# A change to a kernel

A Trainium2 kernel in raw Bass. Each change is traced through the code before it is run; then its result is given, and at the end why.

## The inputs

From the reference program:

~~~python
kernel_name = 'mk_flamingo_gated_d1_seqx_r2_9fb81b'
~~~

The reference program's inputs, by name, type and shape:

~~~text
x: float32 [4, 1024, 1024]
ctx_512: float32 [4, 1024, 256]
mask_SxS2_bk1: bool [1024, 1024]
mask_BxS2_bf0: bool [4, 1024]
g_xattn: float32 [1]
g_ffn: float32 [1]
L0_xattn_Wq: float32 [256, 256]
L0_xattn_bq: float32 [256]
L0_xattn_Wk: float32 [256, 256]
L0_xattn_bk: float32 [256]
L0_ffn_gate_w: float32 [64, 1024]
L0_ffn_wg: float32 [64, 1024, 384]
L0_ffn_wu: float32 [64, 1024, 384]
L0_ffn_wd: float32 [64, 384, 1024]
~~~

## The kernel

This version passes the check below. Parts that the changes do not touch are left out, as marked.

~~~python
from contextlib import ExitStack
import numpy as np
import concourse.bass as bass
from concourse import mybir
P = 128
ALU = mybir.AluOpType
ACT = mybir.ActivationFunctionType
F32 = mybir.dt.float32
BF16 = mybir.dt.bfloat16
F16 = mybir.dt.float16
I32 = mybir.dt.int32
U32 = mybir.dt.uint32
# ... lines 13 to 15 left out
CAP = 256
TOPK = 8
class Chain:
    def __init__(self, eng, sem):
        self.eng, self.sem, self.base, self.n = eng, sem, 0, 0
    def mark(self, ins):
        ins.then_inc(self.sem, 1)
        self.n += 1
        return self.base + self.n
    def wait(self, value):
        self.eng.wait_ge(self.sem, value)
    def link(self, ins):
        self.wait(self.mark(ins))
    def enter(self, passes_before, per_pass):
        self.start = self.base + self.n
        self.base, self.n = self.start + passes_before * per_pass, 0
    def leave(self, passes, per_pass):
        assert self.n == per_pass, (self.n, per_pass)
        self.base, self.n = self.start + passes * per_pass, 0
def flamingo_moe(nc, x, ctxT, mask, kpm, g_x, g_f, wqT, bqT, wkT, bkT, gwT, wg, wu, wd, out):
    B, CP, CC, S = ctxT.shape
    T, H = x.shape
    E, _, KH, I = wg.shape
    MI = I // P
    TB = S // P
    NH = 512
    D = CC * P
    QS = 4
    QH = H // QS
    QW = QH + E
    NB = QH // 32
    NG = CAP // 32
    N = B * TB
    BIG = 65536.0
    KEY0 = BIG * E
    MID = 2048.0
    ROWS = T + CAP
    assert CP == P and KH * P == H == S and CAP == 2 * P and MI * P == I
    assert QS * 32 == P and NB == KH
    h_rows = nc.dram_tensor("h_rows", [ROWS * QS, QW], F32, kind="Internal").ap()
    h_whole = h_rows.rearrange("(t q) c -> t q c", q=QS)
    with ExitStack() as ctx:
        def sem(name):
            return ctx.enter_context(nc.semaphore(name))
        def sb(name, shape, dt, where=ctx):
            return where.enter_context(nc.sbuf_tensor(name, shape, dt))
        raw_g = [sb(f"raw_g{u}", [P, KH, I], F32) for u in range(2)]
        raw_u = [sb(f"raw_u{u}", [P, KH, I], F32) for u in range(2)]
        raw_d = sb("raw_d", [P, MI, H], F32)
        ident = sb("ident", [P, P], F32)
        table = sb("table", [P, 2, E], I32)
        piece_table = sb("piece_table", [P, NG, E], I32)
        a_mem = ExitStack()
        before = sb("before", [P, P], BF16, a_mem)
        ones = sb("ones", [P, P], BF16, a_mem)
        expert_no = sb("expert_no", [P, E], F32, a_mem)
        free_rows = sb("free_rows", [P, 2, E], F32, a_mem)
# ... lines 73 to 84 stand in the diff
        b_qk = sb("b_qk", [P, 2, CC], F32, a_mem)
        gw_sb = sb("gw_sb", [P, KH, E], F32, a_mem)
        mask_u8 = raw_g[1][:].rearrange("p k i -> p (k i)").bitcast(U8)[:, 0:TB * S].rearrange("p (j s) -> p j s", j=TB)
        mask_add = sb("mask_add", [P, TB, S], BF16, a_mem)
        kpm_u8 = sb("kpm_u8", [P, S], U8, a_mem)
        kpm_add = sb("kpm_add", [P, S], BF16, a_mem)
        both_add = sb("both_add", [P, 2, S], BF16, a_mem)
        ctx_sb = [sb(f"ctx_sb{i}", [P, CC, S], F32, a_mem) for i in range(2)]
        qk = [sb(f"qk{i}", [P, 2, CC, S], F32, a_mem) for i in range(2)]
        xb = [sb(f"xb{i}", [P, H], F32, a_mem) for i in range(4)]
        junk = [sb(f"junk{i}", [P, S], BF16, a_mem) for i in range(2)]
        zb = [sb(f"zb{i}", [P, S], F32, a_mem) for i in range(2)]
        hT = sb("hT", [P, KH, P], F32, a_mem)
        hrow = [sb(f"hrow{i}", [P, QS, QW], F32, a_mem) for i in range(4)]
        xsum = sb("xsum", [P, 4], F32, a_mem)
        nmean = sb("nmean", [P, 4], F32, a_mem)
        nmean1 = sb("nmean1", [P, 4], F32, a_mem)
        shift = sb("shift", [P, 1], F32, a_mem)
# ... lines 103 to 112 stand in the diff
        sel = [sb(f"sel{i}", [P, E], BF16, a_mem) for i in range(2)]
        taken = [sb(f"taken{i}", [P, E], BF16, a_mem) for i in range(2)]
        e8 = sb("e8", [P, TOPK], F32, a_mem)
# ... lines 116 to 122 stand in the diff
        a_mem.close()
        split_g = [sb(f"split_g{u}", [P, 2, KH, I], BF16) for u in range(2)]
        split_u = [sb(f"split_u{u}", [P, 2, KH, I], BF16) for u in range(2)]
        split_d = sb("split_d", [P, 2, MI, H], BF16)
        xg = [sb(f"xg{u}", [P, NG, QW], F32) for u in range(2)]
        xt = sb("xt", [P, KH, CAP], F32)
        xT = [sb(f"xT{u}", [P, KH, 2, CAP], BF16) for u in range(2)]
        g_idx = [sb(f"g_idx{u}", [P, NG], I32) for u in range(2)]
        s_idx = [sb(f"s_idx{u}", [P, 2], I32) for u in range(2)]
        wcol = [sb(f"wcol{u}", [P, 2], F32) for u in range(2)]
        sil = sb("sil", [P, MI, CAP], F32)
        prod = sb("prod", [P, MI, CAP], F32)
        act = [sb(f"act{u}", [P, 2, MI, CAP], BF16) for u in range(2)]
# ... lines 136 to 141 left out
        rows_cleared = sem("rows_cleared")
        ctx_loaded = [sem(f"ctx_loaded{i}") for i in range(2)]
        kpm_loaded = sem("kpm_loaded")
        kpm_used = sem("kpm_used")
        mask_used = sem("mask_used")
        w_loaded = sem("w_loaded")
        proj_done = sem("proj_done")
        proj_out = sem("proj_out")
        scores_done = sem("scores_done")
        scores_used = sem("scores_used")
        x_loaded = [sem(f"x_loaded{i}") for i in range(4)]
        x_summed = sem("x_summed")
        nmean_ready = sem("nmean_ready")
# ... lines 155 to 161 stand in the diff
        var_ready = sem("var_ready")
        norm_ready = sem("norm_ready")
        h_done = sem("h_done")
        hT_done = sem("hT_done")
        hT_out = sem("hT_out")
        logits_done = sem("logits_done")
        chosen = sem("chosen")
        pos_done = sem("pos_done")
        ew_done = sem("ew_done")
        routed = sem("routed")
# ... lines 172 to 177 stand in the diff
        table_made = sem("table_made")
        dve_chain = sem("dve_chain")
        pool_chain = sem("pool_chain")
        g_loaded = [sem(f"g_loaded{u}") for u in range(2)]
        u_loaded = [sem(f"u_loaded{u}") for u in range(2)]
        d_loaded = sem("d_loaded")
        g_high, g_low = sem("g_high"), sem("g_low")
        u_high, u_low = sem("u_high"), sem("u_low")
        d_high, d_low = sem("d_high"), sem("d_low")
        gathered = [sem(f"gathered{u}") for u in range(2)]
        wcol_ready = sem("wcol_ready")
# ... lines 189 to 192 left out
        gu_done = sem("gu_done")
        sil_done = sem("sil_done")
        act_ready = sem("act_ready")
        down_done = sem("down_done")
        down_out = sem("down_out")
        scattered = sem("scattered")
        CONSTS = 9
        SMALL = KH
        p_mem = ExitStack()
        ps = lambda name, shape, dt, where: where.enter_context(nc.psum_tensor(name, shape, dt))
        ps_s = ps("ps_s", [P, S], F32, p_mem)
# ... lines 204 to 210 stand in the diff
        ps_d = [ps(f"ps_d{i}", [P, NH], F32, ctx) for i in range(4)]
        block = ctx.enter_context(nc.Block())
        CHUNKS = [(1, 0, 0), (1, 0, 1), (1, 1, 0), (1, 1, 1), (0, 0, 0), (0, 1, 0), (0, 0, 1), (0, 1, 1)]
        def attention_done(eng):
            eng.wait_ge(routed, N)
            for i in range(4):
                eng.wait_ge(x1_stored[i], 16 * N // 4)
                eng.wait_ge(h_stored[i], 16 * N // 4)
            eng.wait_ge(table_made, 1)
        @block.sync
        def _(sp):
            def load_ctx(b):
                sp.dma_start(ctx_sb[b % 2][:], ctxT[b]).then_inc(ctx_loaded[b % 2], 16)
            def load_kpm(b):
                sp.dma_start(kpm_u8[:], kpm[b].partition_broadcast(P)).then_inc(kpm_loaded, 16)
            def load_x(g):
                sp.dma_start(xb[g % 4][:], x[g * P:(g + 1) * P, :]).then_inc(x_loaded[g % 4], 16)
            def load_expert(e, u):
                sp.dma_start(raw_g[u][:], wg[bass.ds(e, 1)].rearrange("e p k i -> p (e k) i")).then_inc(g_loaded[u], 16)
                sp.dma_start(raw_u[u][:], wu[bass.ds(e, 1)].rearrange("e p k i -> p (e k) i")).then_inc(u_loaded[u], 16)
            def load_down(e):
                sp.dma_start(raw_d[:], wd[bass.ds(e, 1)].rearrange("e p m h -> p (e m) h")).then_inc(d_loaded, 16)
            def store_h(g):
                sp.wait_ge(routed, g + 1)
                sp.dma_start(h_whole[g * P:(g + 1) * P], hrow[g % 4][:]).then_inc(h_stored[g % 4], 16)
            sp.dma_start(w_qk[:, 1], wkT).then_inc(w_loaded, 16)
            sp.dma_start(b_qk[:, 1], bkT).then_inc(w_loaded, 16)
            load_ctx(0)
            sp.dma_start(w_qk[:, 0], wqT).then_inc(w_loaded, 16)
            sp.dma_start(b_qk[:, 0], bqT).then_inc(w_loaded, 16)
            load_x(0)
            sp.dma_start(gates[:, 0:1], g_x.partition_broadcast(P)).then_inc(gates_loaded, 16)
            sp.dma_start(gates[:, 1:2], g_f.partition_broadcast(P)).then_inc(gates_loaded, 16)
            load_kpm(0)
            sp.dma_start(mask_u8, mask.rearrange("(j p) s -> p j s", p=P)).then_inc(mask_loaded, 16)
            load_x(1)
            for k in range(KH):
                r = slice(k % QS * 32, k % QS * 32 + 32)
                sp.dma_start(gw_sb[r, k // QS::2], gwT[:, k].rearrange("(q i) e -> i q e", i=32)).then_inc(small_loaded, 16)
# ... lines 250 to 252 left out
            sp.wait_ge(consts_made, CONSTS)
            for half in range(2):
                r = slice(T + half * P, T + (half + 1) * P)
                sp.dma_start(h_whole[r], hrow[3][:]).then_inc(rows_cleared, 16)
                sp.dma_start(out[r, :].rearrange("t (q c) -> t q c", q=QS), hrow[3][:, :, 0:QH]).then_inc(rows_cleared, 16)
            for g in range(N):
                b, j = g // TB, g % TB
                if 1 <= g < N - 3:
                    sp.wait_ge(x1_stored[(g - 1) % 4], 16 * ((g - 1) // 4 + 1))
                    sp.wait_ge(h_done, g)
                    load_x(g + 3)
                sp.wait_ge(x1_ready, g + 1)
# ... lines 265 to 277 stand in the diff
                if j == 0 and b < B - 1:
                    sp.wait_ge(kpm_used, b + 1)
                    load_kpm(b + 1)
            for g in (N - 2, N - 1):
                store_h(g)
            def expert(e, u, ahead):
                if ahead >= 1:
                    sp.wait_ge(d_low, 2 * e + 2)
                    load_down(e + 1)
                if ahead >= 2:
                    sp.wait_ge(g_low, 2 * e + 2)
                    sp.wait_ge(u_low, 2 * e + 2)
                    load_expert(e + 2, u)
            with sp.Fori(0, E // 2 - 1) as i:
# ... lines 292 to 294 left out
            sp.wait_ge(scattered, 32 * E)
        @block.tensor
        def _(pe):
            def project(b, i):
                which, o, n = CHUNKS[i]
                bank = ps_t[:, 0:NH // P].rearrange("p k t -> p (k t)") if b == 0 and i % 2 else ps_j[:]
                pe.wait_ge(ctx_loaded[b % 2], 16 * (b // 2 + 1))
                behind = 8 * b + i - (1 if b == 0 else 0)
                if behind > 0:
                    pe.wait_ge(proj_out, behind)
                for k in range(CC):
                    mm = pe.matmul(bank, w_qk[:, which, k, o * P:(o + 1) * P], ctx_sb[b % 2][:, k, n * NH:(n + 1) * NH],
                                   start=(k == 0), stop=(k == CC - 1))
                mm.then_inc(proj_done, 1)
            def scores(g):
                b, j = g // TB, g % TB
                pe.wait_ge(proj_out, 8 * b + (6 if j < TB // 2 else 8))
                if g:
                    pe.wait_ge(scores_used, g)
                for n in range(S // NH):
                    for k in range(CC):
                        mm = pe.matmul(ps_s[:, n * NH:(n + 1) * NH], qk[b % 2][:, 0, k, j * P:(j + 1) * P],
                                       qk[b % 2][:, 1, k, n * NH:(n + 1) * NH], start=(k == 0), stop=(k == CC - 1))
                mm.then_inc(scores_done, 1)
            def turn_h(g):
                pe.wait_ge(h_done, g + 1)
                if g:
                    pe.wait_ge(hT_out, g)
                for k in range(KH):
                    mm = pe.transpose(ps_t[:, k, :], hrow[g % 4][:, k // 2, k % 2 * P:(k % 2 + 1) * P], ident[:])
# ... lines 325 to 334 stand in the diff
                if g:
                    pe.wait_ge(routed, g)
                pe.matmul(ps_p[:], before[:], sel[g % 2][:], start=True, stop=False)
                pe.matmul(ps_p[:], ones[:], taken[g % 2][:], start=False, stop=True).then_inc(pos_done, 1)
# ... lines 339 to 350 stand in the diff
            scores(0)
            project(0, 6)
            scores(1)
            project(0, 7)
            pe.wait_ge(small_loaded, 16 * SMALL)
            pe.wait_ge(consts_made, CONSTS)
            for g in range(N + 3):
                if g + 2 < N:
                    scores(g + 2)
                if 1 <= g <= N:
# ... lines 361 to 368 stand in the diff
                    positions(g - 1)
                if g == N:
                    counts()
            PAIRS = ((0, 0), (0, 1), (1, 0))
            def gate_up(e, u, m, first=False):
                if not first:
                    pe.wait_ge(act_ready, MI * e - MI + m + 1)
                for t, w in ((0, split_g[u]), (1, split_u[u])):
                    if m == 0:
                        pe.wait_ge((g_low, u_low)[t], 2 * e + 2)
                    for k in range(KH):
                        if m == 0 and t == 0 and k % 2 == 0:
                            pe.wait_ge(xT_out, 4 * e + k // 2 + 1)
                        for wi, xi in PAIRS:
                            mm = pe.matmul(ps_gu[m][:, t, :], w[:, wi, k, m * P:(m + 1) * P], xT[u][:, k, xi, :],
                                           start=(k == 0 and (wi, xi) == (0, 0)),
                                           stop=(k == KH - 1 and (wi, xi) == (1, 0)))
                mm.then_inc(gu_done, 1)
            def down_part(u, n, ms):
                half, c = n // 2, n % 2
                for m in ms:
                    for wi, ai in PAIRS:
                        mm = pe.matmul(ps_d[n][:], act[u][:, ai, m, half * P:(half + 1) * P],
# ... lines 392 to 394 left out
                return mm
# ... lines 396 to 420 left out
        def _(s):
            s.wait_ge(w_loaded, 16 * 4)
            def project_out(b, i):
                which, o, n = CHUNKS[i]
                bank = ps_t[:, 0:NH // P].rearrange("p k t -> p (k t)") if b == 0 and i % 2 else ps_j[:]
                s.wait_ge(proj_done, 8 * b + i + 1)
                if b >= 2 and i == 0:
                    s.wait_ge(scores_done, (b - 1) * TB)
                s.activation(qk[b % 2][:, which, o, n * NH:(n + 1) * NH], bank, ACT.Identity,
                             bias=b_qk[:, which, o:o + 1]).then_inc(proj_out, 1)
            def x_sum(g):
# ... lines 432 to 436 left out
                s.activation(junk[0][:], xb[g % 4][:], ACT.Identity, accum_out=xsum[:, g % 4:g % 4 + 1]).then_inc(x_summed, 1)
            def x_square(g):
# ... lines 439 to 442 left out
                s.activation(junk[0][:], xb[g % 4][:], ACT.Square, bias=nmean[:, g % 4:g % 4 + 1],
                             accum_out=xssq[:, g % 4:g % 4 + 1]).then_inc(x_squared, 1)
            def x1_square(g):
                s.wait_ge(x1_ready, g + 1)
                s.wait_ge(nmean1_ready, g + 1)
                if g:
                    s.wait_ge(x1_squared, g)
                s.activation(junk[1][:], xb[g % 4][:], ACT.Square, bias=nmean1[:, g % 4:g % 4 + 1],
                             accum_out=x1ssq[:, g % 2:g % 2 + 1]).then_inc(x1_squared, 1)
            def softmax(g):
# ... lines 453 to 458 stand in the diff
                    s.wait_ge(logits_done, g)
                s.activation(hT[:], ps_t[:], ACT.Copy).then_inc(hT_out, 1)
            def expert_weights(g):
                u = g % 2
                s.wait_ge(chosen, g + 1)
# ... lines 464 to 470 stand in the diff
            s.activation(tanh_g[:], gates[:], ACT.Tanh).then_inc(tanh_ready, 1)
            for g in range(3):
                x_sum(g)
            x_square(0)
            x_square(1)
            project_out(0, 6)
            for g in range(N + 2):
                if g < N:
                    softmax(g)
                if g == 0:
                    project_out(0, 7)
                if 1 <= g <= N:
                    turned_out(g - 1)
                if g + 2 < N:
                    x_square(g + 2)
                if g < N:
# ... lines 487 to 496 stand in the diff
                if not first:
                    s.wait_ge(gu_done, MI * e - MI)
                ks = slice(part * KH // 2, (part + 1) * KH // 2)
                s.activation(split_g[u][:, 0, ks], raw_g[u][:, ks], ACT.Copy).then_inc(g_high, 1)
            def up_high(e, u, part, first=False):
                s.wait_ge(u_loaded[u], 8 * (e - u) + 16)
                if not first:
                    s.wait_ge(gu_done, MI * e - MI)
                ks = slice(part * KH // 2, (part + 1) * KH // 2)
                s.activation(split_u[u][:, 0, ks], raw_u[u][:, ks], ACT.Copy).then_inc(u_high, 1)
            def down_high(e, part, first=False):
                s.wait_ge(d_loaded, 16 * e + 16)
# ... lines 509 to 511 left out
                s.activation(split_d[:, 0, :, cs], raw_d[:, :, cs], ACT.Copy).then_inc(d_high, 1)
# ... lines 513 to 518 left out
            def weights(e, u):
                for q in range(QS):
                    r = slice(q * 32, (q + 1) * 32)
                    s.activation(wcol[u][r], xg[u][r, q::QS, bass.ds(e + QH, 1)].rearrange("p t e -> p (t e)"), ACT.Copy
                                 ).then_inc(wcol_ready, 1)
            def rows_out(e, u, first=False):
                s.wait_ge(wcol_ready, QS * e + QS)
                if not first:
                    s.wait_ge(scattered, 32 * e - 32)
                for n in range(4):
                    s.wait_ge(down_done, 4 * e + n + 1)
                    s.activation(ob[u][:, n // 2, n % 2 * NH:(n % 2 + 1) * NH], ps_d[n][:], ACT.Copy,
                                 scale=wcol[u][:, n // 2:n // 2 + 1]).then_inc(down_out, 1)
            def expert(e, u, first=False, last=False):
# ... lines 533 to 535 left out
                if not last:
# ... lines 537 to 539 left out
                if not last:
# ... lines 541 to 546 left out
                if not last:
# ... lines 548 to 566 left out
        def _(v):
            chain = Chain(v, dve_chain)
            def minus_mean(g):
                f = g % 4
                v.wait_ge(x_summed, g + 1)
                v.tensor_scalar(nmean[:, f:f + 1], xsum[:, f:f + 1], -1.0 / H, None, ALU.mult).then_inc(nmean_ready, 1)
                v.tensor_scalar(nmean1[:, f:f + 1], xsum[:, f:f + 1], -1.0 / H, shift[:], ALU.mult, ALU.add
                                ).then_inc(nmean1_ready, 1)
            def x_variance(g):
                v.wait_ge(x_squared, g + 1)
                return v.tensor_scalar(sc[g % 2][:, 7:8], xssq[:, g % 4:g % 4 + 1], D / H, D * LN_EPS, ALU.mult, ALU.add)
            def x1_variance(g):
                v.wait_ge(x1_squared, g + 1)
                return v.tensor_scalar(sc[g % 2][:, 6:7], x1ssq[:, g % 2:g % 2 + 1], 1.0 / H, LN_EPS, ALU.mult, ALU.add)
            def scaled_scores(g):
                v.wait_ge(nmean_ready, g + 1)
                v.wait_ge(scores_done, g + 1)
                v.scalar_tensor_tensor(zb[g % 2][:], xb[g % 4][:], nmean[:, g % 4:g % 4 + 1], ps_s[:], ALU.add,
# ... lines 585 to 598 stand in the diff
                chain.wait(t)
                v.scalar_tensor_tensor(c[:, 2:3], c[:, 3:4], -1.0, norm[u][:, 1:2], ALU.mult, ALU.mult
                                       ).then_inc(z_ready, 1)
            def route(g):
                u = g % 2
                v.wait_ge(pos_done, g + 1)
                t = chain.mark(v.scalar_tensor_tensor(q_[:], sel[u][:], -BIG, ps_p[:], ALU.mult, ALU.add))
# ... lines 606 to 612 stand in the diff
                yield
                chain.wait(t)
                t = chain.mark(v.tensor_scalar(where8[u][:], key8[:], -1.0, KEY0, ALU.mult, ALU.add))
                yield
                chain.wait(t)
                chain.mark(v.tensor_single_scalar(halves[:, 0], where8[u][:], 7, ALU.logical_shift_right))
                t = chain.mark(v.tensor_single_scalar(halves[:, 1], where8[u][:], 127, ALU.bitwise_and))
                yield
                chain.wait(t)
                v.tensor_copy(spot[u][:], halves[:]).then_inc(spots_ready, 1)
                yield
# ... lines 624 to 653 stand in the diff
                if g >= 1:
                    v.wait_ge(pos_done, g)
                t = chain.mark(v.tensor_scalar(sel[u][:], left[:], -3.0e38, None, ALU.is_le))
                yield
                chain.wait(t)
                v.tensor_tensor(taken[1 - u][:], taken[u][:], sel[u][:], ALU.add).then_inc(chosen, 1)
                yield
            v.wait_ge(mask_loaded, 16)
            for j in range(TB):
                v.tensor_scalar(mask_add[:, j], mask_u8[:, j], MASKED, None, ALU.mult).then_inc(mask_used, 1)
                if j == 0:
                    key_mask(0)
            chain.mark(v.memset(taken[0][:], 0.0))
            v.wait_ge(tanh_ready, 1)
            chain.link(v.tensor_scalar(shift[:], tanh_g[:, 0:1], -1.0 / H, None, ALU.mult))
            minus_mean(0)
            minus_mean(1)
            x_variance(0).then_inc(var_ready, 1)
# ... lines 672 to 678 stand in the diff
                places = route(g - 2) if g >= 2 else iter(())
                if g + 2 < N:
                    minus_mean(g + 2)
                if g + 1 < N:
                    if (g + 1) % TB == 0:
                        key_mask((g + 1) // TB)
                    scaled_scores(g + 1)
                next(places, None)
                v.wait_ge(exp_done, g + 1)
                t = chain.mark(v.reciprocal(c[:, 4:5], psum_p[:, u:u + 1]))
                next(places, None)
                chain.wait(t)
                t = chain.mark(v.tensor_tensor(c[:, 5:6], c[:, 4:5], tanh_g[:, 0:1], ALU.mult))
                next(places, None)
                chain.wait(t)
                v.wait_ge(x_squared, g + 1)
                v.scalar_tensor_tensor(xb[f][:], zb[u][:], c[:, 5:6], xb[f][:], ALU.mult, ALU.add).then_inc(x1_ready, 1)
# ... lines 696 to 708 stand in the diff
            for steps in (route(N - 2), choose(N - 1), route(N - 1)):
# ... lines 710 to 716 stand in the diff
            v.scalar_tensor_tensor(table[:], ps_w[:, 0], MID, fill[:], ALU.add, ALU.add).then_inc(table_made, 1)
            v.wait_ge(table_made, 1)
            for q in range(QS):
                for part in range(QS):
                    v.tensor_scalar(piece_table[q * 32:(q + 1) * 32, part::QS], table[part * 32:(part + 1) * 32],
                                    float(QS), float(q), ALU.mult, ALU.add).then_inc(pieces_made, 1)
            attention_done(v)
            def gate_low(e, u, part):
                v.wait_ge(g_high, 2 * e + part + 1)
                ks = slice(part * KH // 2, (part + 1) * KH // 2)
                v.tensor_tensor(split_g[u][:, 1, ks], raw_g[u][:, ks], split_g[u][:, 0, ks], ALU.subtract).then_inc(g_low, 1)
            def up_low(e, u, part):
                v.wait_ge(u_high, 2 * e + part + 1)
                ks = slice(part * KH // 2, (part + 1) * KH // 2)
                v.tensor_tensor(split_u[u][:, 1, ks], raw_u[u][:, ks], split_u[u][:, 0, ks], ALU.subtract).then_inc(u_low, 1)
            def down_low(e, part):
                v.wait_ge(d_high, 2 * e + part + 1)
                cs = slice(part * NH, (part + 1) * NH)
                v.tensor_tensor(split_d[:, 1, :, cs], raw_d[:, :, cs], split_d[:, 0, :, cs], ALU.subtract
                                ).then_inc(d_low, 1)
            def activate(e, u, m, first):
# ... lines 738 to 740 left out
                chain.link(v.tensor_tensor(prod[:, m], sil[:, m], ps_gu[m][:, 1], ALU.mult))
                chain.link(v.tensor_copy(act[u][:, 0, m], prod[:, m]))
# ... lines 743 to 753 left out
            def expert(e, u, first=False, last=False):
                if not last:
# ... lines 756 to 759 left out
                if not last:
# ... lines 761 to 763 left out
                if not last:
# ... lines 765 to 770 left out
                if not last:
                    gate_low(e + 1, 1 - u, 1)
                activate(e, u, 2, first)
                if not last:
# ... lines 775 to 791 left out
            expert(E - 2, 0)
            expert(E - 1, 1, False, True)
        @block.gpsimd
        def _(p):
            chain = Chain(p, pool_chain)
            p.memset(ones[:], 1.0).then_inc(consts_made, 1)
            p.memset(half_pow[:], -0.5).then_inc(consts_made, 1)
            p.memset(ident[:], 0.0)
            made = chain.mark(p.memset(before[:], 1.0))
            p.memset(hrow[3][:], 0.0).then_inc(consts_made, 1)
            p.iota(free_rows[:], pattern=[[1, 2], [0, E]], base=T, channel_multiplier=2,
# ... lines 803 to 809 stand in the diff
            chain.wait(made)
            p.affine_select(out=ident[:], in_=ident[:], compare_op=ALU.not_equal, fill=1.0, base=0,
# ... lines 812 to 823 stand in the diff
                if g >= 2:
# ... lines 825 to 851 stand in the diff
            last_row = p.alloc_register("last_row")
            p.reg_mov(last_row, ROWS - 1)
            last_piece = p.alloc_register("last_piece")
            p.reg_mov(last_piece, QS * ROWS - 1)
            def hold():
                p.reg_alu(last_row, last_row, ROWS - 1, op=ALU.min)
                p.reg_alu(last_piece, last_piece, QS * ROWS - 1, op=ALU.min)
            def gather(e, u):
                chain.link(p.tensor_copy(g_idx[u][:], piece_table[:, :, bass.ds(e, 1)].rearrange("p g e -> p (g e)")))
                hold()
                for g in range(NG):
# ... lines 863 to 867 left out
            def rows(e, u, first=False):
                if not first:
                    p.wait_ge(scattered, 32 * e - 32)
                chain.link(p.tensor_copy(s_idx[u][:], table[:, :, bass.ds(e, 1)].rearrange("p t e -> p (t e)")))
            def add_rows(e, u, first=False):
                if not first:
                    p.wait_ge(scattered, 32 * e)
                for half in range(2):
                    p.wait_ge(down_out, 4 * e + 2 * half + 2)
                    hold()
                    p.indirect_dma_start(
                        out=out, out_offset=bass.IndirectOffsetOnAxis(ap=s_idx[u][:, half:half + 1].bitcast(U32), axis=0),
                        in_=ob[u][:, half, :], in_offset=None, bounds_check=last_row, oob_is_err=True,
                        compute_op=ALU.add,
                    ).then_inc(scattered, 16)
            def expert(e, u, first=0, ahead=2):
                if ahead >= 2:
                    p.wait_ge(turned, 4 * e + 4)
                    p.wait_ge(wcol_ready, QS * e + QS)
# ... lines 887 to 902 left out
def kernel(**inputs):
# ... lines 904 to 906 left out
    B, S, H = a["x"].shape
    E, _, I = a["L0_ffn_wg"].shape
# ... lines 909 to 912 left out
    arrays = {
# ... lines 914 to 918 left out
        "wqT": tiles(a["L0_xattn_Wq"].T, 0), "bqT": tiles(a["L0_xattn_bq"], 0),
        "wkT": tiles(a["L0_xattn_Wk"].T, 0), "bkT": tiles(a["L0_xattn_bk"], 0),
        "gwT": tiles(a["L0_ffn_gate_w"].T, 0),
        "wg": tiles(a["L0_ffn_wg"], 1), "wu": tiles(a["L0_ffn_wu"], 1), "wd": tiles(a["L0_ffn_wd"], 1),
# ... lines 923 to 929 left out
    out = nc.dram_tensor("out", (B * S + CAP, H), F32, kind="ExternalOutput").ap()
# ... lines 931 to 933 left out
~~~

## The check

Each version is built for the chip and then run in the instruction-level simulator with its race detector on. The run must end, and the outputs must be finite and agree with the reference within bounds. A version can fail by a data race, a semaphore race, a deadlock, NaN or inf, wrong values, a read of memory that it has not written, or a refusal by the build. The simulator fills memory that was never written with NaN and refuses most reads of bytes that still belong to an earlier tile.

## Change 1, to the kernel above

~~~diff
--- before.py
+++ after.py
@@ -73,12 +73,11 @@
         empty = sb("empty", [P, 2, E], F32, a_mem)
         fill = sb("fill", [P, 2, E], F32, a_mem)
         token_no = sb("token_no", [P, N], F32, a_mem)
-        count_up = sb("count_up", [P, P], BF16, a_mem)
+        count_up = sb("count_up", [P, P, TOPK], BF16, a_mem)
         where8 = [sb(f"where8_{i}", [P, TOPK], I32, a_mem) for i in range(2)]
         halves = sb("halves", [P, 2, TOPK], I32, a_mem)
-        spot = [sb(f"spot{i}", [P, 2, TOPK], F32, a_mem) for i in range(2)]
-        at_row = [sb(f"at_row{i}", [P, TOPK, P], F16, a_mem) for i in range(2)]
-        at_col = [sb(f"at_col{i}", [P, TOPK, P], F16, a_mem) for i in range(2)]
+        spot = [sb(f"spot{i}", [P, 2, TOPK], BF16, a_mem) for i in range(2)]
+        at = [sb(f"at{i}", [P, 2, P, TOPK], F16, a_mem) for i in range(2)]
         gates = sb("gates", [P, 2], F32, a_mem)
         tanh_g = sb("tanh_g", [P, 2], F32, a_mem)
         w_qk = sb("w_qk", [P, 2, CC, D], F32, a_mem)
@@ -103,10 +102,10 @@
         xssq = sb("xssq", [P, 4], F32, a_mem)
         x1ssq = sb("x1ssq", [P, 2], F32, a_mem)
         sc = [sb(f"sc{i}", [P, 8], F32, a_mem) for i in range(2)]
+        nbias = [sb(f"nbias{i}", [P, 1], F32, a_mem) for i in range(2)]
         half_pow = sb("half_pow", [P, 2], F32, a_mem)
         norm = [sb(f"norm{i}", [P, 2], F32, a_mem) for i in range(2)]
         psum_p = sb("psum_p", [P, 2], F32, a_mem)
-        lg = [sb(f"lg{i}", [P, E], F32, a_mem) for i in range(2)]
         top = [sb(f"top{i}", [P, TOPK], F32, a_mem) for i in range(2)]
         ntop = [sb(f"ntop{i}", [P, 1], F32, a_mem) for i in range(2)]
         left = sb("left", [P, E], F32, a_mem)
@@ -116,7 +115,6 @@
         e8sum = [sb(f"e8sum{i}", [P, 1], F32, a_mem) for i in range(2)]
         ew = [sb(f"ew{i}", [P, E], F32, a_mem) for i in range(2)]
         q_ = sb("q_", [P, E], F32, a_mem)
-        fits = sb("fits", [P, E], F32, a_mem)
         key = sb("key", [P, E], F32, a_mem)
         key8 = sb("key8", [P, TOPK], F32, a_mem)
         r8 = sb("r8", [P, 2], F32, a_mem)
@@ -155,7 +153,7 @@
         nmean1_ready = sem("nmean1_ready")
         x_squared = sem("x_squared")
         x1_squared = sem("x1_squared")
-        both_made = sem("both_made")
+        nbias_ready = sem("nbias_ready")
         z_ready = sem("z_ready")
         exp_done = sem("exp_done")
         x1_ready = sem("x1_ready")
@@ -172,6 +170,7 @@
         x1_stored = [sem(f"x1_stored{i}") for i in range(4)]
         h_stored = [sem(f"h_stored{i}") for i in range(4)]
         spots_ready = sem("spots_ready")
+        one_hot = sem("one_hot")
         hot = sem("hot")
         placed = sem("placed")
         counted = sem("counted")
@@ -204,7 +203,7 @@
         ps_t = ps("ps_t", [P, KH, P], F32, p_mem)
         ps_j = ps("ps_j", [P, NH], F32, p_mem)
         ps_w = ps("ps_w", [P, NH // (2 * E), 2, E], F32, p_mem)
-        ps_l = ps("ps_l", [P, E], F32, p_mem)
+        ps_l = ps("ps_l", [P, 2, E], F32, p_mem)
         ps_p = ps("ps_p", [P, E], F32, p_mem)
         p_mem.close()
         ps_gu = [ps(f"ps_gu{m}", [P, 2, CAP], F32, ctx) for m in range(MI)]
@@ -265,13 +264,6 @@
                 sp.dma_start(out[g * P:(g + 1) * P, :], xb[g % 4][:]).then_inc(x1_stored[g % 4], 16)
                 if g >= 2:
                     store_h(g - 2)
-                if g == TB:
-                    load_expert(0, 0)
-                if g == TB + 2:
-                    load_down(0)
-                if g == TB + 4:
-                    sp.wait_ge(mask_used, TB)
-                    load_expert(1, 1)
                 if j == 0 and b < B - 2:
                     sp.wait_ge(proj_done, 8 * (b + 1))
                     load_ctx(b + 2)
@@ -325,10 +317,10 @@
                 mm.then_inc(hT_done, 1)
             def logits(g):
                 pe.wait_ge(hT_out, g + 1)
-                if g:
-                    pe.wait_ge(chosen, g)
+                if g >= 2:
+                    pe.wait_ge(ew_done, g - 1)
                 for k in range(KH):
-                    mm = pe.matmul(ps_l[:], hT[:, k, :], gw_sb[:, k, :], start=(k == 0), stop=(k == KH - 1))
+                    mm = pe.matmul(ps_l[:, g % 2], hT[:, k, :], gw_sb[:, k, :], start=(k == 0), stop=(k == KH - 1))
                 mm.then_inc(logits_done, 1)
             def positions(g):
                 pe.wait_ge(chosen, g + 1)
@@ -339,12 +331,13 @@
             def places(g):
                 pe.wait_ge(hot, g + 1)
                 for k in range(TOPK):
-                    mm = pe.matmul(ps_w[:, 0], at_row[g % 2][:, k], at_col[g % 2][:, k],
+                    mm = pe.matmul(ps_w[:, 0], at[g % 2][:, 0, :, k], at[g % 2][:, 1, :, k],
                                    start=(g == 0 and k == 0), stop=(g == N - 1 and k == TOPK - 1))
                 mm.then_inc(placed, 1)
             def counts():
                 pe.wait_ge(chosen, N)
-                pe.matmul(ps_l[:], ones[:], taken[N % 2][:], start=True, stop=True).then_inc(counted, 1)
+                pe.wait_ge(ew_done, N - 1)
+                pe.matmul(ps_l[:, N % 2], ones[:], taken[N % 2][:], start=True, stop=True).then_inc(counted, 1)
             pe.wait_ge(w_loaded, 16 * 4)
             for i in range(6):
                 project(0, i)
@@ -361,8 +354,9 @@
                     logits(g - 1)
                 if g >= 3:
                     places(g - 3)
-                if g + TB < N:
-                    project(g // TB + 1, g % TB)
+                for c in ((0, 1) if g == 0 else (g + 1,)):
+                    if c + TB < N:
+                        project(c // TB + 1, c % TB)
                 if g < N:
                     turn_h(g)
                 if 1 <= g <= N:
@@ -453,6 +447,16 @@
                 s.wait_ge(z_ready, g + 1)
                 s.activation(zb[g % 2][:], zb[g % 2][:], ACT.Exp, bias=sc[g % 2][:, 2:3], scale=norm[g % 2][:, 1:2],
                              accum_out=psum_p[:, g % 2:g % 2 + 1]).then_inc(exp_done, 1)
+            def normalize(g):
+                s.wait_ge(norm_ready, g + 3)
+                s.wait_ge(nbias_ready, g + 1)
+                if g == 3:
+                    s.wait_ge(rows_cleared, 16 * 4)
+                if g >= 4:
+                    s.wait_ge(h_stored[g % 4], 16 * (g // 4))
+                s.activation(hrow[g % 4][:, :, 0:QH].rearrange("p q (k i) -> p k q i", i=32),
+                             xb[g % 4][:].rearrange("p (k q i) -> p k q i", q=QS, i=32), ACT.Identity,
+                             bias=nbias[g % 2][:], scale=norm[g % 2][:, 0:1]).then_inc(h_done, 1)
             def turned_out(g):
                 s.wait_ge(hT_done, g + 1)
                 if g:
@@ -464,7 +468,10 @@
                 if g:
                     s.wait_ge(ew_done, g)
                 s.activation(e8[:], top[u][:], ACT.Exp, bias=ntop[u][:], accum_out=e8sum[u][:])
-                s.activation(ew[u][:], lg[u][:], ACT.Exp, bias=ntop[u][:]).then_inc(ew_done, 1)
+                s.activation(ew[u][:], ps_l[:, u], ACT.Exp, bias=ntop[u][:]).then_inc(ew_done, 1)
+            def first_weights(e):
+                s.dma_start(raw_g[e][:], wg[e]).then_inc(g_loaded[e], 16)
+                s.dma_start(raw_u[e][:], wu[e]).then_inc(u_loaded[e], 16)
             for i in range(6):
                 project_out(0, i)
             s.wait_ge(gates_loaded, 32)
@@ -487,10 +494,20 @@
                     x1_square(g)
                 if g >= 2:
                     expert_weights(g - 2)
-                if 1 <= g and g - 1 + TB < N:
-                    project_out((g - 1) // TB + 1, (g - 1) % TB)
+                for c in ((0, 1) if g == 0 else (g + 1,)):
+                    if c + TB < N:
+                        project_out(c // TB + 1, c % TB)
                 if g + 3 < N:
                     x_sum(g + 3)
+                if g < N:
+                    normalize(g)
+                if g == TB:
+                    first_weights(0)
+                if g == TB + 2:
+                    s.dma_start(raw_d[:], wd[0]).then_inc(d_loaded, 16)
+                if g == TB + 4:
+                    s.wait_ge(mask_used, TB)
+                    first_weights(1)
             attention_done(s)
             def gate_high(e, u, part, first=False):
                 s.wait_ge(g_loaded[u], 8 * (e - u) + 16)
@@ -585,14 +602,21 @@
                                        ALU.mult).then_inc(scores_used, 1)
             def key_mask(b):
                 v.wait_ge(kpm_loaded, 16 * (b + 1))
-                if b:
-                    v.wait_ge(both_made, b * TB)
                 v.tensor_scalar(kpm_add[:], kpm_u8[:], MASKED, None, ALU.mult).then_inc(kpm_used, 1)
-            def row_max(g):
+            def both(g):
+                v.wait_ge(kpm_used, g // TB + 1)
+                return chain.mark(v.tensor_tensor(both_add[:, g % 2], mask_add[:, g % TB], kpm_add[:], ALU.add))
+            def minus_mean1(g):
+                v.wait_ge(norm_ready, g + 3)
+                if g >= 2:
+                    v.wait_ge(h_done, g - 1)
+                v.tensor_tensor(nbias[g % 2][:], nmean1[:, g % 4:g % 4 + 1], norm[g % 2][:, 0:1], ALU.mult
+                                ).then_inc(nbias_ready, 1)
+            def row_max(g, both_at):
                 u = g % 2
                 c = sc[u]
                 v.wait_ge(scores_used, g + 1)
-                v.wait_ge(both_made, g + 1)
+                chain.wait(both_at)
                 t = chain.mark(v.tensor_tensor_reduce(zb[u][:], zb[u][:], both_add[:, u], 1.0, -3.0e38, ALU.add,
                                                       ALU.max, c[:, 3:4]))
                 v.wait_ge(norm_ready, g + 1)
@@ -606,7 +630,6 @@
                 yield
                 chain.wait(t)
                 t = chain.mark(v.scalar_tensor_tensor(key[:], q_[:], -float(E), expert_no[:], ALU.mult, ALU.subtract))
-                v.tensor_scalar(fits[:], q_[:], CAP - BIG, None, ALU.is_lt)
                 yield
                 chain.wait(t)
                 t = chain.mark(v.max(key8[:], key[:]))
@@ -624,30 +647,26 @@
                 v.wait_ge(spots_ready, g + 1)
                 if g >= 2:
                     v.wait_ge(placed, g - 1)
-                for k in range(TOPK):
-                    v.tensor_scalar(at_row[u][:, k], count_up[:], spot[u][:, 0, k:k + 1], None, ALU.is_equal)
-                    last = v.tensor_scalar(at_col[u][:, k], count_up[:], spot[u][:, 1, k:k + 1], token_no[:, g:g + 1],
-                                          ALU.is_equal, ALU.mult)
-                last.then_inc(hot, 1)
+                v.tensor_tensor(at[u][:], count_up[:].unsqueeze(1).to_broadcast([P, 2, P, TOPK]),
+                                spot[u][:].unsqueeze(2).to_broadcast([P, 2, P, TOPK]), ALU.is_equal).then_inc(one_hot, 1)
+                v.wait_ge(one_hot, g + 1)
+                v.tensor_scalar(at[u][:, 1], at[u][:, 1], token_no[:, g:g + 1], None, ALU.mult).then_inc(hot, 1)
                 yield
                 v.wait_ge(ew_done, g + 1)
                 chain.link(v.reciprocal(r8[:, 0:1], e8sum[u][:]))
                 chain.link(v.tensor_tensor(r8[:, 1:2], r8[:, 0:1], tanh_g[:, 1:2], ALU.mult))
-                v.scalar_tensor_tensor(hrow[g % 4][:, :, QH:QW], ew[u][:].unsqueeze(1).to_broadcast([P, QS, E]), r8[:, 1:2],
-                                       fits[:].unsqueeze(1).to_broadcast([P, QS, E]), ALU.mult, ALU.mult).then_inc(routed, 1)
+                v.tensor_scalar(hrow[g % 4][:, :, QH:QW], ew[u][:].unsqueeze(1).to_broadcast([P, QS, E]), r8[:, 1:2], None,
+                                ALU.mult).then_inc(routed, 1)
                 yield
             def choose(g):
                 u = g % 2
                 v.wait_ge(logits_done, g + 1)
                 if g >= 2:
                     v.wait_ge(ew_done, g - 1)
-                t = chain.mark(v.tensor_copy(lg[u][:], ps_l[:]))
-                yield
-                chain.wait(t)
-                t = chain.mark(v.max(top[u][:], lg[u][:]))
-                yield
-                chain.wait(t)
-                t = chain.mark(v.match_replace(left[:], top[u][:], lg[u][:], -3.0e38))
+                t = chain.mark(v.max(top[u][:], ps_l[:, u]))
+                yield
+                chain.wait(t)
+                t = chain.mark(v.match_replace(left[:], top[u][:], ps_l[:, u], -3.0e38))
                 v.tensor_scalar(ntop[u][:], top[u][:, 0:1], -1.0, None, ALU.mult)
                 yield
                 chain.wait(t)
@@ -672,7 +691,7 @@
             x_variance(1).then_inc(var_ready, 1)
             v.wait_ge(consts_made, CONSTS)
             scaled_scores(0)
-            row_max(0)
+            row_max(0, both(0))
             for g in range(N):
                 u, f = g % 2, g % 4
                 c = sc[u]
@@ -696,13 +715,17 @@
                 next(places, None)
                 next(places, None)
                 next(places, None)
+                if g + 1 < N:
+                    both_at = both(g + 1)
+                next(places, None)
                 if g + 2 < N:
                     chain.mark(x_variance(g + 2))
                 x1_variance(g).then_inc(var_ready, 1)
                 for _ in places:
                     pass
                 if g + 1 < N:
-                    row_max(g + 1)
+                    row_max(g + 1, both_at)
+                minus_mean1(g)
                 if g >= 1:
                     for _ in choose(g - 1):
                         pass
@@ -710,7 +733,7 @@
                 for _ in steps:
                     pass
             v.wait_ge(counted, 1)
-            chain.link(v.scalar_tensor_tensor(empty[:], free_rows[:], -float(T), ps_l[:].unsqueeze(1).to_broadcast([P, 2, E]),
+            chain.link(v.scalar_tensor_tensor(empty[:], free_rows[:], -float(T), ps_l[:, N % 2].unsqueeze(1).to_broadcast([P, 2, E]),
                                               ALU.add, ALU.is_ge))
             chain.link(v.scalar_tensor_tensor(fill[:], free_rows[:], -MID, empty[:], ALU.add, ALU.mult))
             v.wait_ge(placed, N)
@@ -803,7 +826,7 @@
                    allow_small_or_imprecise_dtypes=True).then_inc(consts_made, 1)
             p.iota(token_no[:], pattern=[[P, N]], base=-int(MID), channel_multiplier=1,
                    allow_small_or_imprecise_dtypes=True).then_inc(consts_made, 1)
-            p.iota(count_up[:], pattern=[[1, P]], base=0, channel_multiplier=0,
+            p.iota(count_up[:], pattern=[[1, P], [0, TOPK]], base=0, channel_multiplier=0,
                    allow_small_or_imprecise_dtypes=True).then_inc(consts_made, 1)
             p.iota(expert_no[:], pattern=[[1, E]], base=0, channel_multiplier=0,
                    allow_small_or_imprecise_dtypes=True).then_inc(consts_made, 1)
@@ -812,12 +835,6 @@
                             pattern=[[-1, P]], channel_multiplier=1).then_inc(consts_made, 1)
             p.affine_select(out=before[:], in_=before[:], compare_op=ALU.is_gt, fill=0.0, base=0,
                             pattern=[[1, P]], channel_multiplier=-1).then_inc(consts_made, 1)
-            def both(g):
-                p.wait_ge(kpm_used, g // TB + 1)
-                p.wait_ge(mask_used, min(g + 1, TB))
-                if g >= 2:
-                    p.wait_ge(z_ready, g - 1)
-                p.tensor_tensor(both_add[:, g % 2], mask_add[:, g % TB], kpm_add[:], ALU.add).then_inc(both_made, 1)
             def inverse_root(g):
                 u = g % 2
                 p.wait_ge(var_ready, g + 3)
@@ -825,27 +842,12 @@
                     p.wait_ge(h_done, g - 1)
                 n = 2 if g + 2 < N else 1
                 p.tensor_tensor(norm[u][:, 0:n], sc[u][:, 6:6 + n], half_pow[:, 0:n], ALU.pow).then_inc(norm_ready, 1)
-            def normalize(g):
-                f = g % 4
-                p.wait_ge(norm_ready, g + 3)
-                p.wait_ge(nmean1_ready, g + 1)
-                if g == 3:
-                    p.wait_ge(rows_cleared, 16 * 4)
-                if g >= 4:
-                    p.wait_ge(h_stored[f], 16 * (g // 4))
-                p.tensor_scalar(hrow[f][:, :, 0:QH].rearrange("p q (k i) -> p k q i", i=32),
-                                xb[f][:].rearrange("p (k q i) -> p k q i", q=QS, i=32), nmean1[:, f:f + 1],
-                                norm[g % 2][:, 0:1], ALU.add, ALU.mult).then_inc(h_done, 1)
             p.wait_ge(consts_made, CONSTS)
-            both(0)
             for g in range(2):
                 p.wait_ge(var_ready, g + 1)
                 p.tensor_tensor(norm[g][:, 1:2], sc[g][:, 7:8], half_pow[:, 0:1], ALU.pow).then_inc(norm_ready, 1)
             for g in range(N):
-                if g + 1 < N:
-                    both(g + 1)
                 inverse_root(g)
-                normalize(g)
             attention_done(p)
             p.wait_ge(rows_cleared, 16 * 4)
             p.wait_ge(pieces_made, QS * QS)
~~~

### Trace

1. Hunks in order.
 - SBUF: `count_up` becomes [P, P, 8] bf16, `spot` bf16, and `at_row`/`at_col` merge into `at` [P, 2, P, 8].
 - `nbias` is new; `lg` and `fits` go.
 - Semaphores: `both_made` becomes `nbias_ready`; `one_hot` is new.
 - PSUM: `ps_l` becomes [P, 2, E], used by `g % 2`.
 - SP loses the first weight loads; ACT gains them as `first_weights` plus a `raw_d` load.
 - PE: `logits` waits on `ew_done` instead of `chosen`; `places` reads `at`; `counts` uses `ps_l[:, N % 2]`; projections run earlier.
 - ACT gains `normalize`, and `ew` reads `ps_l`.
 - DVE gains `both` and `minus_mean1`, a two-instruction one-hot, and reads of `ps_l` in `choose`.
 - Pool loses `both` and `normalize`; its iota is widened.

2. Sizes. `ps_w[:, 0]` takes 128 columns, so 2E = 128 and E = 64. QW = 320, KH = 8. `activate(e, u, 2, ...)` needs MI of at least 3; `ps_gu` and `ps_d` fit eight banks for MI up to 4, but MI = 4 would already overfill SBUF in the passing code, so MI = 3 is taken. `CHUNKS` gives CC = 2, D = 256.
 - Persistent: 4 × 12288 + 12288 + 512 + 512 + 2048 = 64512 bytes.
 - Large attention tensors: `at` 8192, `w_qk` 4096, `gw_sb` 2048, `mask_add` 16384, `kpm` 3072, `both_add` 4096, `ctx_sb` 16384, `qk` 32768, `xb` 16384, `junk` 4096, `zb` 8192, `hT` 4096, `hrow` 20480, `count_up` 2048, which is 142336. The small ones come to about 4.8 KB.
 - Total is about 211600 bytes, against roughly 212992 usable. The change adds about 1 KB net and still fits, with little margin even if small tensors are rounded up to 32 bytes.

3. One-hot values. `key` gives `where8 = E*pos + expert`; the row is `where8 >> 7`, the column `& 127`. Values 0..127 are exact in bf16. An overflowing row is at least 128 and rounds to no value below 128, so it never matches. `token_no` multiplies `at[:, 1]` in place over an identical pattern, after `v.wait_ge(one_hot, g + 1)`. The broadcasts have three free dims, and the iota pattern [[1,P],[0,8]] matches its tile. Without `fits`, a dropped token keeps a nonzero weight in `hrow`, but no table entry names it for that expert, so that weight is not used.

4. Buffer reuse of `at`. `v.wait_ge(placed, g - 1)` before writing `at[g%2]` covers `places(g - 2)`. `hot` is attached to the second, in-place instruction, which follows `one_hot`. PE reads a step of 8 fp16 elements, which is element-aligned. Closed.

5. `both` on DVE. Does dropping `mask_used` leave `mask_add` unordered? All TB mask writes precede `chain.link(v.tensor_scalar(shift...` in DVE's FIFO, and that link waits for a later DVE completion. `kpm_add` is covered by `v.wait_ge(kpm_used, ...)`. `key_mask(b)` overwrites `kpm_add` only after the previous `both` was waited on by `chain.wait(both_at)` in `row_max`. Closed.

6. `normalize` on ACT. The Pool form (x + nmean1)*norm becomes x*norm + nmean1*norm, the same value. `norm_ready` reaches 2 + (g + 1) = g + 3 at `inverse_root(g)`, matching both waits. `nbias[g%2]` is rewritten after `h_done` ≥ g - 1, i.e. `normalize(g-2)`. `hrow[3]` is guarded by `rows_cleared` 64, and later slots by `h_stored`. `xb` is reloaded only after `h_done`. Closed.

7. Deadlock test at a middle trip g. ACT runs softmax(g), turned_out(g-1), x_square(g+2), x1_square(g), expert_weights(g-2), project_out, x_sum(g+3), normalize(g). DVE's three `next(places)` before `x1_ready` reach only `key8`. The four after it reach the one-hot; the `ew_done` wait comes later still, after `x1_variance`, so x1_square(g) is not behind expert_weights(g-2). `minus_mean1(g)` precedes choose(g-1) and needs only Pool. x_sum(g+3) needs `load_x(g+3)`, which waits for `h_done` = g from the earlier trip. At g = 0, project(1,0) waits `proj_out` 8, given by project_out(0,7) earlier in that ACT trip. Projection c = g + 1 meets scores(8b) in time: at PE trip 8b-2 it needs chunk 5, issued at trip 8b-4. No cycle.

8. Weight loads on ACT. `first_weights(1)` waits `mask_used` TB, protecting the `mask_u8` alias in `raw_g[1]`. SP's later loads wait on `g_low`, `u_low` and `d_low`, so the two issuers' increments are ordered. Closed.

9. `ps_l`, address by address. `logits(g)` overwrites half g%2 after `ew_done` ≥ g - 1, so ACT's read in `expert_weights(g-2)` is finished, and `chosen` was passed in earlier `positions`. `first_mm` clears bits, not the other half's data. Values are safe byte for byte.

10. `ps_l`, bank by bank. Both halves span 512 bytes. Even if the tensor is not padded to a bank, the preceding tensors total 12 KiB, so both halves stay in one 2 KiB bank. Can PE write one half while another engine reads the other?
 - DVE: `choose(g-1)` ends with `chosen` = g, and PE passes `positions(g-1)` before `logits(g)`. Ordered.
 - ACT: `expert_weights(g-1)` reads `ps_l[:, (g-1)%2]` in ACT trip g+1. `logits(g)` needs `hT_out` g+1, which turned_out(g) issues earlier in that same trip, and only `ew_done` g-1, i.e. expert_weights(g-2). Nothing makes PE wait for `ew_done` = g, or makes expert_weights(g-1) wait for `logits_done` = g+1.
 
 With g = 4, PE writes half 0 under `ew_done` ≥ 3 while ACT may read half 1 for token block 3. The removed `lg` copy had kept this ACT read out of PSUM.

11. The tail repeats it more tightly. `counts()` waits `chosen` N and `ew_done` N-1, then writes half N%2 = 0 (N is a multiple of 8). `expert_weights(N-1)` waits `chosen` N and reads half 1. Both become eligible on the same increment, with no edge between them. The Trainium skill's PSUM page says two engines on one bank and quadrant at once collide even at disjoint columns, and asks for semaphore guarding by bank, not by address.

12. Weighing. Steps 2 to 9 close; the tightest was SBUF space. The one unordered pair is PE's matmul into one half of `ps_l` against ACT's `ew` read of the other half, a PSUM bank conflict present in nearly every trip and again in `counts`. The bytes are disjoint, so a detector judging only addresses would let it by, and the values would then be right. That is the doubt. The forecast is a bank conflict reported as a data race.

Verdict before the run: it fails with a data race (chance of passing: 44 in 100).

### Result

The version failed with a data race.

~~~text
PsumBankConflict: PSUM bank conflict (core 0): Activation READ(ps_l) and the earlier PE WRITE(ps_l) both use PSUM bank 6, partitions 0-31, and nothing orders them: the earlier instruction is PE instruction #76 and engine Activation is only synchronized with PE instructions through #64.
Prior Instruction I-466 :  PE Matmult out=[dt.float32@ps_l_set+64:[[128, 128], [1, 64]]] in=[dt.float32@gw_sb_set+448:[[512, 128], [1, 64]], dt.float32@hT_set+896:[[1024, 128], [1, 128]]] start_tensor_calc=False stop_tensor_calc=True tile_size=(128, 128) tile_position=(0, 0)  update:S[logits_done]++1
Current Instruction I-2676 : ACT Activation out=[dt.float32@ew0_set:[[64, 128], [1, 64]]] in=[dt.float32@ps_l_set:[[128, 128], [1, 64]], dt.float32@ntop0_set:[[1, 128], [1, 1]], 1, 0] func=ActivationFunctionType.Exp  update:S[ew_done]++1
~~~

## Trying a fix

Step 10 found it: PE #76 is the last matmul of a `logits` writing `ps_l_set+64`, while the `ew0` Exp reads half 0 in bank 6, synchronized only through PE #64. Step 11 names the same slip in `counts`. PE must wait for the preceding block's `ew_done`.

~~~diff
--- before.py
+++ after.py
@@ -318,6 +318,6 @@
             def logits(g):
                 pe.wait_ge(hT_out, g + 1)
-                if g >= 2:
-                    pe.wait_ge(ew_done, g - 1)
+                if g:
+                    pe.wait_ge(ew_done, g)
                 for k in range(KH):
                     mm = pe.matmul(ps_l[:, g % 2], hT[:, k, :], gw_sb[:, k, :], start=(k == 0), stop=(k == KH - 1))
@@ -337,5 +337,5 @@
             def counts():
                 pe.wait_ge(chosen, N)
-                pe.wait_ge(ew_done, N - 1)
+                pe.wait_ge(ew_done, N)
                 pe.matmul(ps_l[:, N % 2], ones[:], taken[N % 2][:], start=True, stop=True).then_inc(counted, 1)
             pe.wait_ge(w_loaded, 16 * 4)
~~~

With `ew_done` at g, `expert_weights(g - 1)` has finished before `logits(g)` writes the bank, and the next `choose` is ordered behind it too. Deadlock is the new risk: ACT trip g + 1 needs only `chosen` g and PE work ahead of `logits(g)`, and the last `ew_done` needs `chosen` N, released before `counts`. No memory is added. A fault hidden behind the first, in `normalize` or the tail, remains the main doubt. Chance of passing: 77 in 100.

The patched version passed the check.

The pass confirms the two waits together in the simulator; the patched version was not run on a chip, and neither wait was tried alone. It cures the fault and keeps the `lg` copy out, but gives up the overlap of `expert_weights(g - 1)` with `logits(g)`. Both halves of `ps_l` are still used in turn, but the second one no longer lets a write to `ps_l` start before the previous block's reads end. "PE must wait" is too strong: restoring the `lg` copy would also keep ACT's read out of the bank. "needs only `chosen` g" is false: `x1_square(g + 1)` first needs DVE's `x1_ready` g + 2. That increment does not wait for `logits(g)`, so no cycle follows.

## Why change 1 failed

The deciding rule is in the Trainium skill's PSUM page and in the message: two engines on one bank and quadrant need ordering even at disjoint columns. Before the change, DVE copied `ps_l` into `lg`, ACT read only `lg`, and `pe.wait_ge(chosen, g)` held PE's next write behind DVE's read. On a chip an actual overlap raises `PSUM_COLLISION` and can corrupt the read, by that page; whether these two overlap in time there is not run.

The trace in hindsight. The forecast of step 12 was right. Step 10 decided it, and its 12 KiB sum gives the reported bank. One clause of step 7 is false: `minus_mean1(g)` does not need only Pool, since `v.wait_ge(h_done, g - 1)` also waits for ACT's `normalize(g-2)`; that runs in an earlier ACT trip, so no cycle follows and the verdict does not rest on it. Step 11's `counts()` pair is the same fault in the tail; the message shows only the `logits` case, and the patched version orders both. The result settles step 12's doubt: for these two engines in PSUM the checker judges by bank and quadrant, not by byte address. The patched version keeps the one-hot, `normalize`, `both` and weight-load changes, which agrees with the verdicts of steps 3 to 8 in the simulator.

To carry over. When a PSUM tile is split into halves for double buffering, or an SBUF copy of it is dropped, check every pair of engines per bank and quadrant: a wait that frees one half does not order accesses to the other half of the same bank.
